# A change to a kernel

A Trainium2 kernel in raw Bass. Each change is traced through the code before it is run; then its result is given, and at the end why.

## The inputs

From the reference program:

~~~python
kernel_name = 'mk_prb_d1_jaxref_r8_0bf9f9'
~~~

The reference program's inputs, by name, type and shape:

~~~text
L0_attn_hidden_states: float32 [2, 1024, 512]
L0_attn_W_in: float32 [2048, 512]
L0_attn_conv_w: float32 [1024, 4]
L0_attn_conv_b: float32 [1024]
L0_attn_Wx: float32 [64, 1024]
L0_attn_dt_ln_w: float32 [32]
L0_attn_b_ln_w: float32 [16]
L0_attn_c_ln_w: float32 [16]
L0_attn_Wdt: float32 [1024, 32]
L0_attn_dt_bias: float32 [1024]
L0_attn_A: float32 [1024, 16]
L0_attn_D_param: float32 [1024]
L0_attn_W_out: float32 [512, 1024]
L0_ffn_qweight_gu: uint32 [64, 2752]
L0_ffn_qzeros_gu: uint32 [4, 344]
L0_ffn_scales_gu: float32 [4, 2752]
L0_ffn_g_idx_gu: int32 [512]
L0_ffn_qweight_down: uint32 [172, 512]
L0_ffn_qzeros_down: uint32 [10, 64]
L0_ffn_scales_down: float32 [10, 512]
L0_ffn_g_idx_down: int32 [1376]
~~~

## The kernel

This version passes the check below. Parts that the changes do not touch are left out, as marked.

~~~python
from contextlib import ExitStack
import concourse.bass as bass
from concourse import mybir
ALU = mybir.AluOpType
ACT = mybir.ActivationFunctionType
F32 = mybir.dt.float32
F32R = mybir.dt.float32r
U32 = mybir.dt.uint32
I32 = mybir.dt.int32
P = 128
T = 512
HID = 512
KT = HID // P
D = 1024
NC = D // P
# ... lines 16 to 29 left out
STEPS = NC * SPC
FIRST = 0
NA, NBR = 3, 3
# ... lines 33 to 35 left out
HEAD = 8
EXP_LEAD = 2
POOL_LAG = 3
SUM_LAG = 3
# ... lines 40 to 44 left out
EARLY = -10
DTZ_STEP = [13 * q - 4 for q in range(1, NC // 2)]
ROWS_STEP = 60
LOAD_X_STEP = 10
LN_STEP = 30
# ... lines 50 to 58 left out
def since(slots, s):
    return next(d for d in range(1, STEPS) if slots[s - d] == slots[s])
# ... lines 61 to 67 left out
def items(s):
# ... lines 69 to 72 left out
    order += [("xt", t) for t in at(XT_STEP, s)]
    order += [("u", c) for c in at(U_STEP, s)]
    if s == MS_STEP:
        order.append(("ms", 0))
    if s == DTZ0_STEP:
        order += [("dtz", 0), ("dtz", 1)]
    order += [("wout", c) for c in at(WOUT_STEP, s)]
    if s - STEPS >= EARLY:
        order += block_items(s - STEPS)
    return order
ITERATION = [*range(HEAD, STEPS), *range(HEAD)]
ALL_ITEMS = [x for s in ITERATION for x in items(s)]
AHEAD = {x for s in range(EARLY, HEAD) for x in block_items(s)} | {("wout", NC - 1)}
E_ORDER = [x for s in range(EARLY, STEPS) for x in block_items(s) if x[0] != "up"]
PSUM_ORDER = [x for x in ALL_ITEMS if x[0] not in ("down", "wout")]
RING_A = [x for x in ALL_ITEMS if x[0] in ("gate", "u", "wout")]
# ... lines 89 to 94 stand in the diff
UNIT |= {("g", j): 3 * NC + 2 * j for j in range(NF)}
UNIT |= {("up", j): 3 * NC + 2 * j + 1 for j in range(NF)}
UNIT |= {("down", j): 3 * NC + 2 * NF + j for j in range(NF)}
UNITS = len(UNIT)
KIND = {n: kind for kind, n in UNIT.items()}
VEC_LINKS = 110
ACT_LINKS = 4
def build(nc, x, W_in, conv_w, conv_b, Wx, dt_ln_w, b_ln_w, c_ln_w, Wdt, dt_bias, A, D_param, W_out,
          qw_gu, qz_gu, sc_gu, idx_gu, qw_d, qz_d, sc_d, idx_d, consts, out):
# ... lines 104 to 110 stand in the diff
    ctx = ExitStack()
    with ctx:
        def sb(name, shape, dt=F32):
            return ctx.enter_context(nc.sbuf_tensor(name, shape, dt))
        def sem(name):
            return ctx.enter_context(nc.semaphore(name))
        units = nc.dram_tensor("weight_units", [UNITS, P, 2 * T], F32, kind="Internal").ap()
        bc_dram = nc.dram_tensor("bc_rows", [2 * N, T], F32, kind="Internal").ap()
        bc_all = sb("bc_all", [P, 2 * N * T])
        B_bc = bc_all[:, 0:N * T].rearrange("p (n t) -> p n t", n=N)
        C_bc = bc_all[:, N * T:2 * N * T].rearrange("p (n t) -> p n t", n=N)
        ring_a = sb("ring_a", [P, NA, 2, T], F32R)
        ring_b = sb("ring_b", [P, NBR, 2, T], F32R)
        ssm = sb("ssm", [P, (NDA + NHB) * PAIR * T])
        dA = ssm[:, 0:NDA * PAIR * T].rearrange("p (b k t) -> p b k t", b=NDA, k=PAIR)
        hb = ssm[:, NDA * PAIR * T:].rearrange("p (b k t) -> p b k t", b=NHB, k=PAIR)
        xT = sb("xT", [P, 2, KT, T], F32R)
# ... lines 128 to 133 left out
        y_hl = sb("y_hl", [P, 2, T], F32R)
        u_raw = sb("u_raw", [P, NCV, T + HALO])
        conv = sb("conv", [P, NCV, T])
        e_cg = sb("e_cg", [P, T])
        sp_l = sb("sp_l", [P, 2, T])
        delta = sb("delta", [P, 4, T])
        du = sb("du", [P, 2, T])
        ud = sb("ud", [P, 2, T])
        xdn = sb("xdn", [P, T])
        WxT = sb("WxT", [P, NC, XP])
        WdtT = sb("WdtT", [P, D])
        A_sb = sb("A_sb", [P, NC, N])
        cst = sb("cst", [P, consts.shape[1]])
        ident = cst[:, 0:P]
        mean_m = cst[:, P:2 * P]
        row_col = cst[:, 2 * P:2 * P + 1]
# ... lines 150 to 156 stand in the diff
        dtb = sb("dtb", [P, NC])
        dpar = sb("dpar", [P, NC])
        lnw = sb("lnw", [P, 1])
        carry = sb("carry", [P, NC * N])
        halo = sb("halo", [P, NC, HALO])
        st6 = sb("st6", [P, KT, 6])
        mv = sb("mv", [P, KT, 2])
        rstd = sb("rstd", [P, KT])
        nmr = sb("nmr", [P, KT])
        ps = ctx.enter_context(nc.psum_tensor("ps", [P, 8, T], F32))
        acc = ps[:, 0:4, :]
        PB = [ps[:, 4, :], ps[:, 5, :]]
        Y = ps[:, 6, :]
        M = ps[:, 7, :]
        const_full = sem("const_full"); vec_full = sem("vec_full")
        zeroed = sem("zeroed")
# ... lines 173 to 187 left out
        bc_stored = sem("bc_stored")
# ... lines 189 to 197 left out
        cv_ready = sem("cv_ready"); ue_ready = sem("ue_ready"); u_ready = sem("u_ready")
        sq_ready = sem("sq_ready"); xdn_ready = sem("xdn_ready")
        rows_full = sem("rows_full"); rows_added = sem("rows_added"); rows_left = sem("rows_left")
# ... lines 201 to 210 left out
        def wait(eng, semaphore, count):
            if not (isinstance(count, int) and count <= 0):
                eng.wait_ge(semaphore, count)
        def iteration(i, kind):
            back = kind in AHEAD
            return (0, -1) if i is None else (i, -back)
        def psum_at(i, shift, kind):
            pos = PSUM_ORDER.index(kind)
            bank, size = pos % 2, len(PSUM_ORDER)
            per = len(range(bank, size, 2))
            prologue = len([k for k in range(PSUM_PRE, size) if k % 2 == bank])
            return (bank, size * i + (size * shift + size - PSUM_PRE + pos + 1),
                    per * i + (per * shift + prologue + pos // 2 + 1))
        def psum_use(i, kind):
            return psum_at(*iteration(i, kind), kind)
        def psum_free(eng, i, kind):
            bank, _, nth = psum_use(i, kind)
            wait(eng, p_read[bank], nth - 1)
        def fill(ring, pre, slots, i, shift, kind):
# ... lines 230 to 236 stand in the diff
                eng.wait_ge(a_full[slot], 16 * times)
                return ring_a, slot
            slot, times = fill(RING_B, B_PRE, NBR, *iteration(i, kind), kind)
            eng.wait_ge(b_full[slot], 16 * times)
            return ring_b, slot
        WORDS = 2 * F * KT
        win_tiles = [ssm[:, 0:NC * HID].rearrange("p (r h) -> p r h", r=NC), u]
        words = bc_all[:, 0:WORDS].bitcast(U32).rearrange("p (k f) -> p k f", k=KT)
        wout_nat = bc_all[:, WORDS:WORDS + HID // P * D].rearrange("p (f d) -> p f d", f=HID // P)
        dword_tiles = [u, wout_nat[:, 0:HID // P, 0:HID]]
        dwords = [dword_tiles[j // NC][:, j % NC, :].bitcast(U32) for j in range(NF)]
        didx = u_raw[:].rearrange("p b t -> p (b t)")[0:G_D, 0:F]
        sc_raw = ssm[0:G_GU, 0:2 * F]
        z_int = ssm[0:G_GU, 2 * F:4 * F].bitcast(U32)
        qz_raw = ssm[0:G_GU, 4 * F:4 * F + F // 4].bitcast(U32)
        gidx = ffn_e[0:G_GU, :]
# ... lines 253 to 272 left out
        def unit_view(tile, n):
            kind, k = KIND[n]
            if kind in ("g", "up") and width(k) < P:
                return tile.rearrange("p a (k f) -> p a k f", k=KT)[:, :, :, 0:width(k)]
# ... lines 277 to 281 left out
        def unit_used(sp, i, shift, kind):
            if kind[0] == "down":
                wait(sp, down_done, NF * i + (NF * shift + kind[1] + 1))
            elif kind == ("wout", NC - 1):
                wait(sp, wout_done, chunk_no(i, NC * shift + NC - 1))
            elif kind[0] == "wout":
                wait(sp, wout_done, chunk_no(i, NC * shift + kind[1]))
            else:
                wait(sp, p_full, psum_at(i, shift, kind)[1])
        def load_down_words(sp):
            full = F // P
            for r in range(8):
                for tile, lo, hi in ((dword_tiles[0], 0, NC), (dword_tiles[1], NC, full)):
                    sp.dma_start(tile[r:P:8, 0:hi - lo, :].bitcast(U32),
                                 qw_d[P // 8 * lo:P // 8 * hi, :].rearrange("(j w) f -> w j f", w=P // 8)
                                 ).then_inc(dwords_full, 16)
                sp.dma_start(dwords[full][r:F - full * P:8, :], qw_d[P // 8 * full:, :]).then_inc(dwords_full, 16)
        def out_project(pe, into_acc, i, c):
            _, slot = unit_slot(pe, i, ("wout", c % NC))
            pe.wait_ge(yl_ready, chunk_no(i, c))
            into_acc(ring_a, slot, P, y_hl, wout_done, last_of_block=c == -1)
        block = ctx.enter_context(nc.Block())
        @block.sync
        def _(sp):
            def load_x(m, block_no):
                for t in range(KT):
                    sp.dma_start(lnx[t], x_tok[block_no, t]).then_inc(ln_full, 16)
            win_v = W_in.rearrange("(r p) h -> p r h", p=P)
            sp.dma_start(cst[:], consts).then_inc(const_full, 16)
            sp.dma_start(win_tiles[0], win_v[:, 0:NC, :]).then_inc(win_full[0], 16)
            sp.dma_start(u[:], win_v[:, NC:2 * NC, :]).then_inc(win_full[1], 16)
            sp.dma_start(wout_nat, W_out.rearrange("(f p) d -> p f d", p=P)).then_inc(wout_full, 16)
            load_x(FIRST, 0)
            for n in range(UNITS):
                if n == NC:
                    sp.wait_ge(prep_mm, NC)
                    sp.dma_start(sc_raw, sc_gu).then_inc(scale_full, 16)
                    sp.dma_start(qz_raw, qz_gu).then_inc(scale_full, 16)
                    for r in range(8):
                        sp.dma_start(words[r:P:8, :, :],
                                     qw_gu.rearrange("(k w) f -> w k f", k=KT)).then_inc(words_full, 16)
                if n == DEQ + 1:
                    sp.wait_ge(prep_mm, DEQ)
                    load_down_words(sp)
                sp.wait_ge(prep_lo, n + 1)
                sp.dma_start(unit_dram(n), unit_view(stage[n % STAGES].bitcast(F32), n)).then_inc(stored[n % STAGES], 16)
            for k in range(STAGES):
                sp.wait_ge(stored[k], 16 * len(range(k, UNITS, STAGES)))
            def load(i, shift, kind):
                ring, pre, slots, tile, full = ((RING_A, A_PRE, NA, ring_a, a_full) if kind in RING_A
# ... lines 332 to 337 stand in the diff
                    unit_used(sp, i, shift - (before < 0), ring[before])
                sp.dma_start(unit_view(tile[:, pos % slots].bitcast(F32), n), unit_dram(n)).then_inc(
                    full[pos % slots], 16)
            for kind in ALL_ITEMS[ALL_ITEMS.index(("u", 0)):]:
                if kind in UNIT:
                    load(0, -1, kind)
            for kind in RING_A[-NA:]:
# ... lines 345 to 363 stand in the diff
                for k, (a, b) in enumerate(((0, 0), (0, 1), (1, 0))):
                    last = nc.tensor.matmul(psum, stat(a), mov(b), start=start and k == 0, stop=stop and k == 2,
                                            skip_group_check=True)
                return last
            pe.wait_ge(const_full, 16)
            pe.wait_ge(wsmall_full, 32)
            for c in range(NC):
                last = nc.tensor.transpose(ps[:, 4, c * XP:(c + 1) * XP], wx_nat[:, c * P:(c + 1) * P],
                                           ident[0:XP, 0:XP])
            for c in range(NC):
                last = nc.tensor.transpose(ps[0:R, 5 + c // 4, c % 4 * P:(c % 4 + 1) * P], wdt_nat[:, c, :], ident)
            last.then_inc(small_t, 1)
            for n in range(UNITS):
                kind, k = KIND[n]
                if n in (0, NC):
                    pe.wait_ge(win_full[n // NC], 16)
# ... lines 380 to 392 left out
                for f in range(KT):
# ... lines 394 to 396 left out
                    elif kind == "wout":
                        last = nc.tensor.transpose(bank, wout_nat[:, f, k * P:(k + 1) * P], ident)
                    elif kind in ("g", "up"):
# ... lines 400 to 413 left out
            def project(i, kind, bank, w):
                ring, slot = unit_slot(pe, i, kind)
                psum_free(pe, i, kind)
                for f in range(KT):
                    last = parts3(PB[bank][0:w, :], lambda a: ring[:, slot, a, f * P:f * P + w],
                                  lambda b: xT[:, b, f, :], f == 0, f == KT - 1)
                last.then_inc(p_full, 1)
            def into_acc(ring, slot, rows, hl, done, first=False, last_of_block=False):
                for t in range(KT):
                    last = parts3(acc[:, t, :], lambda a: hl[0:rows, a, t * P:(t + 1) * P],
                                  lambda b: ring[0:rows, slot, b, :], first, last_of_block)
                last.then_inc(done, 1)
            def transposes(i, t):
# ... lines 427 to 429 left out
                for f in range(KT):
                    last = nc.tensor.transpose(PB[bank][:, f * P:(f + 1) * P], lnx[t][:, f * P:(f + 1) * P], ident)
                last.then_inc(p_full, 1)
            def x_project(m, c):
                if c == 0:
                    wait(pe, xdn_ready, m)
                pe.wait_ge(u_ready, NC * m + (c + 1))
# ... lines 437 to 453 left out
            def state_sum(i, s):
                c, g = divmod(s, SPC)
                if PREADD[s]:
                    pe.wait_ge(pair_added, added_no(i, s))
                else:
                    pe.wait_ge(p_done, step_no(i, s))
                if g == 0:
                    pe.wait_ge(y_added, chunk_no(i, c - 1))
                pairs = 1 if PREADD[s] else PAIR
                for k in range(pairs):
                    last = nc.tensor.matmul(Y, ident, dA[:, DA_SLOT[s], k, :], start=(g == 0 and k == 0),
                                            stop=(g == SPC - 1 and k == pairs - 1), skip_group_check=True)
                last.then_inc(nsum_done, 1)
            def mlp(i, s):
                for kind in block_items(s):
                    bank, _, _ = psum_use(i, kind)
                    project(i, kind, bank, width(kind[1]) if kind[0] in ("g", "up") else P)
            def front(i, m, s):
                for t in at(XT_STEP, s):
                    if t == 0:
                        pe.wait_ge(ln_norm, m + 1)
                    transposes(i, t)
                for c in at(U_STEP, s):
                    if c == 0:
                        pe.wait_ge(xt_ready, KT * m + KT)
                    bank, _, _ = psum_use(i, ("u", c))
                    project(i, ("u", c), bank, P)
                for c in at(WX_STEP, s):
                    x_project(m, c)
                if s == MS_STEP:
                    mean_squares(i, m)
# ... lines 485 to 491 stand in the diff
                for k in (0, 1):
                    for q in at(DTZ_STEP, s - k):
                        delta_rows(i, 2 * q + 2 + k, None)
                for j in at(DOWN_STEP, s):
                    _, slot = unit_slot(pe, i, ("down", j))
                    pe.wait_ge(hl_ready, NF * i + (j + 1))
# ... lines 498 to 511 stand in the diff
                if s - STEPS >= EARLY:
# ... lines 513 to 523 stand in the diff
            def link(ins, i):
                links[i is not None] += 1
                ins.then_inc(act_link, 1)
                n = links[i is not None]
                act.wait_ge(act_link, n if i is None else ACT_LINKS * i + (links[0] + n))
            act.dma_start(wx_nat, Wx).then_inc(wsmall_full, 16)
            act.dma_start(wdt_nat, Wdt.rearrange("(c p) r -> p c r", p=P)).then_inc(wsmall_full, 16)
            act.dma_start(gidx.bitcast(I32), idx_gu.unsqueeze(0).broadcast_to([G_GU, HID])).then_inc(scale_full, 16)
            act.dma_start(didx.bitcast(I32), idx_d.unsqueeze(0).broadcast_to([G_D, F])).then_inc(dscale_full, 16)
            act.dma_start(dsc_raw, sc_d).then_inc(dscale_full, 16)
            act.dma_start(dqz_raw, qz_d).then_inc(dscale_full, 16)
            act.dma_start(cw[:], conv_w.rearrange("(c p) k -> p c k", p=P)).then_inc(vec_full, 16)
            for tile, vec in ((cb, conv_b), (dtb, dt_bias), (dpar, D_param)):
                act.dma_start(tile[:], vec.rearrange("(c p) -> p c", p=P),
                              allow_slow_non_contiguous=True).then_inc(vec_full, 16)
            act.dma_start(A_sb[:], A.rearrange("(c p) n -> p c n", p=P)).then_inc(vec_full, 16)
            for lo, hi, vec in ((0, R, dt_ln_w), (R, R + N, b_ln_w), (R + N, XP, c_ln_w)):
# ... lines 541 to 545 left out
            def layer_norm(m):
                act.wait_ge(ln_stats, m + 1)
                for t in range(KT):
# ... lines 549 to 566 left out
            act.sem_inc(rows_left, 16)
            def x_high(i, t):
                bank, full, _ = psum_use(i, ("xt", t))
                act.wait_ge(p_full, full)
                nc.scalar.copy(xT[:, 0, :, t * P:(t + 1) * P],
                               PB[bank].rearrange("p (k t) -> p k t", k=KT)).then_inc(xh_ready, 1)
            def u_evacuate(i, m, c):
                bank, full, _ = psum_use(i, ("u", c))
                act.wait_ge(p_full, full)
                if m is not FIRST or c >= NCV:
                    act.wait_ge(u_ready, NC * m + (c - NCV + 1))
# ... lines 578 to 580 left out
            def u_tanh(m, c):
                act.wait_ge(cv_ready, NC * m + (c + 1))
                if m is not FIRST or c >= 1:
                    act.wait_ge(u_ready, NC * m + c)
# ... lines 585 to 595 left out
            def store_bc(m):
                act.wait_ge(xdn_ready, m + 1)
                act.dma_start(bc_dram, xdn[R:XP, :]).then_inc(bc_stored, 16)
# ... lines 599 to 607 left out
            def softplus(i, q):
# ... lines 609 to 611 left out
                link(nc.scalar.activation(sp_l[:], sp_l[:], ACT.Exp, scale=-1.0), i)
                nc.scalar.activation(sp_l[:], sp_l[:], ACT.Ln, bias=1.0).then_inc(sp_ready, 1)
            def skip(i, c):
                act.wait_ge(yl_ready, chunk_no(i, c - 2))
                act.wait_ge(u_ready, NC * i + (c + 1))
                nc.scalar.activation(ud[:, c % 2, :], u[:, c % NC, :], ACT.Copy,
                                     scale=dpar[:, c % NC:c % NC + 1]).then_inc(ud_ready, 1)
            def y_high(i, c):
                act.wait_ge(y_gated, chunk_no(i, c))
                act.wait_ge(wout_done, chunk_no(i, c - 1))
                nc.scalar.copy(y_hl[:, 0, :], ud[:, c % 2, :]).then_inc(yh_ready, 1)
# ... lines 623 to 631 left out
            def rows_leave(i):
                for t in range(KT):
                    act.wait_ge(rows_added, KT * i + (t + 1))
                    act.dma_start(out_tok[loop_block[0], t], lnx[t]).then_inc(rows_left, 16)
# ... lines 636 to 644 left out
            def tanh_buffer_free(i, kind):
                pos = E_ORDER.index(kind)
                before, n = E_ORDER[pos - 1]
                if before == "g":
                    wait(act, h_ready, NF * i + (n + 1 - NF * (pos == 0)))
                else:
                    act.wait_ge(gate_ready, chunk_no(i, n - NC * (pos == 0)))
# ... lines 652 to 678 left out
            def front(i, m, s):
                for t in at(XT_STEP, s - 1):
                    x_high(i, t)
                for c in at(U_STEP, s - 1):
                    u_evacuate(i, m, c)
                for c in at(U_STEP, s - 3):
                    u_tanh(m, c)
                if s == MS_STEP:
                    squares(m)
                    root_mean(i, m)
                if s == DTZ0_STEP:
                    store_bc(m)
                if s == DTZ0_STEP + 1:
                    softplus_in(i, 0, NC // 2 * m, NC * m - 2)
                    softplus_in(i, 1, NC // 2 * m, NC * m - 2)
                    softplus(i, 0)
                if s == DTZ0_STEP + 2:
# ... lines 696 to 712 stand in the diff
                    for q in at(DTZ_STEP, s - 1 - k):
# ... lines 714 to 724 stand in the diff
            for k in range(STAGES):
                act.wait_ge(stored[k], 16 * len(range(k, UNITS, STAGES)))
            for s in range(XT_STEP[0], STEPS):
                front(None, FIRST, s)
                if s - STEPS >= EARLY:
                    mlp(0, s - STEPS)
            skip(0, 0)
            for s in range(EXP_LEAD):
                decay(0, s)
# ... lines 734 to 749 stand in the diff
                nc.gpsimd.memset(tile.bitcast(F32), 0.0).then_inc(zeroed, 1)
            def rsqrt_var(m):
                pool.wait_ge(ln_var, m + 1)
                nc.gpsimd.tensor_tensor(rstd[:], rstd[:], minus_half.broadcast_to([P, KT]),
                                        ALU.pow).then_inc(ln_pow, 1)
            rsqrt_var(FIRST)
            for n in range(DEQ, UNITS):
                pool.wait_ge(prep_hi, n + 1)
                nc.gpsimd.tensor_tensor(unit_view(stage[n % STAGES][:, 1:2, :], n),
                                        unit_view(w_deq[n % 2].rearrange("p (a t) -> p a t", a=1), n),
                                        unit_view(stage[n % STAGES][:, 0:1, :], n).bitcast(F32),
                                        ALU.subtract).then_inc(prep_lo, 1)
            pool.sem_inc(dbu_done, STEPS)
            pool.sem_inc(yl_ready, NC)
            def y_low(i, c):
                pool.wait_ge(yh_ready, chunk_no(i, c))
                nc.gpsimd.tensor_tensor(y_hl[:, 1, :], ud[:, c % 2, :], y_hl[:, 0, :].bitcast(F32),
                                        ALU.subtract).then_inc(yl_ready, 1)
            def mlp(i, s):
                for j in at(HIGH_STEP, s - 1):
                    w = width(j)
                    pool.wait_ge(hh_ready, NF * i + (j + 1))
                    nc.gpsimd.tensor_tensor(h_hl[0:w, 1, :], ffn_u[0:w, :], h_hl[0:w, 0, :].bitcast(F32),
                                            ALU.subtract).then_inc(hl_ready, 1)
            def pair_sum(i, s):
                if PREADD[s]:
# ... lines 776 to 782 stand in the diff
                if c == 0:
                    pool.wait_ge(bb_full[g], 16 * (i + 1))
                pool.wait_ge(p_done, step_no(i, s - since(HB_SLOT, s)))
                nc.gpsimd.tensor_tensor(hb[:, HB_SLOT[s], :, :], B_bc[:, g * PAIR:(g + 1) * PAIR, :],
                                        du[:, c % 2, :].unsqueeze(1).broadcast_to([P, PAIR, T]),
                                        ALU.mult).then_inc(dbu_done, 1)
                if not first or s >= POOL_LAG:
                    pair_sum(i, s - POOL_LAG)
# ... lines 791 to 809 stand in the diff
            def link(ins, i=None):
                links[i is not None] += 1
                ins.then_inc(vec_link, 1)
                n = links[i is not None]
                dve.wait_ge(vec_link, n if i is None else VEC_LINKS * i + (links[0] + n))
            def group_rows(idx, groups, tmp, pick_rows, n, parts):
                link(nc.vector.tensor_scalar(tmp, idx.bitcast(I32), 0.0, float(groups), ALU.is_lt, ALU.mult))
                link(nc.vector.tensor_tensor(tmp, tmp, idx.bitcast(I32), ALU.add))
                link(nc.vector.tensor_scalar(tmp, tmp, 0.0, float(groups - 1), ALU.max, ALU.min))
                for lo in range(parts):
                    link(nc.vector.tensor_scalar(pick_rows[LOW * lo:LOW * lo + groups, :], tmp,
                                                 row_col[0:groups, :], None, ALU.is_equal))
            def scale_rows(raw, zero_words, zeros, groups, parts, rows):
                zv = zeros.rearrange("g (w k) -> g w k", k=8)
                for k in range(8):
                    last = nc.vector.tensor_scalar(zv[:, :, k], zero_words, 4 * k, 15, ALU.logical_shift_right,
                                                   ALU.bitwise_and)
                link(last)
                nc.vector.tensor_scalar(rows[0:groups, :], zeros, 1.0, None, ALU.add)
                link(nc.vector.tensor_copy(parts[0:groups, :], raw))
# ... lines 830 to 832 left out
            link(nc.vector.tensor_copy(shift[:], row_col))
            link(nc.vector.tensor_scalar(shift[:], shift[:], 7, 2, ALU.bitwise_and, ALU.logical_shift_left))
# ... lines 835 to 839 left out
            def ln_statistics(i, m):
                dve.wait_ge(ln_full, 16 * KT * (m + 1))
                for t in range(KT):
                    last = nc.vector.bn_stats(st6[:, t, :], lnx[t])
                link(last, i)
                nc.vector.memset(rstd[:], 0.0)
                for t in range(KT):
                    last = nc.vector.bn_aggr(mv[:, t, :], st6[:, t, :])
                link(last, i)
# ... lines 849 to 859 left out
            link(nc.vector.tensor_scalar(cb[:], cb[:], 0.5, None, ALU.mult))
# ... lines 861 to 866 left out
            for n in range(DEQ, UNITS):
# ... lines 868 to 878 left out
                else:
# ... lines 880 to 883 left out
                    wi, Z, S, W = (t.rearrange("p (k f) -> p k f", k=KT)[:, :, 0:w] for t in
# ... lines 885 to 887 left out
                link(nc.vector.tensor_scalar(wi, src, shift[0:rows, :], 15, ALU.logical_shift_right,
                                             ALU.bitwise_and))
                dve.wait_ge(prep_mm, n + 1)
                link(nc.vector.tensor_tensor(wi.bitcast(F32), wi, Z, ALU.subtract))
# ... lines 892 to 904 left out
            dve.sem_inc(rows_added, KT)
            def x_low(i, t):
                bank, _, _ = psum_use(i, ("xt", t))
                m_count = (t + 1) if i is None else KT * i + (KT + t + 1)
                dve.wait_ge(xh_ready, m_count)
                nc.vector.tensor_tensor(xT[:, 1, :, t * P:(t + 1) * P],
                                        PB[bank].rearrange("p (k t) -> p k t", k=KT),
                                        xT[:, 0, :, t * P:(t + 1) * P].bitcast(F32), ALU.subtract
                                        ).then_inc(p_read[bank], 1)
                if t == KT - 1:
                    for b in range(2):
                        _, _, read = psum_use(i, ("xt", KT - 2 + b))
                        dve.wait_ge(p_read[psum_use(i, ("xt", KT - 2 + b))[0]], read)
                    dve.sem_inc(xt_ready, KT)
            def taps(i, m, c):
                bank, _, read = psum_use(i, ("u", c))
                dve.wait_ge(p_read[bank], read)
                link(nc.vector.tensor_scalar(u_raw[:, c % NCV, 0:HALO], halo[:, c, :],
                                             limit(lim0, m), limit(lim0 + nlim, m),
                                             ALU.min, ALU.max), i)
                nc.vector.tensor_copy(halo[:, c, :], u_raw[:, c % NCV, T:T + HALO])
                for k in range(TAPS - 1):
                    ins = nc.vector.scalar_tensor_tensor(conv[:, c % NCV, :], u_raw[:, c % NCV, k:k + T],
                                                         cw[:, c, k:k + 1], conv[:, c % NCV, :], ALU.mult, ALU.add)
                    if k < TAPS - 2:
                        link(ins, i)
                ins.then_inc(cv_ready, 1)
            def u_silu(i, m, c):
# ... lines 933 to 935 left out
                nc.vector.scalar_tensor_tensor(u[:, c, :], e_cg[:], 1.0, conv[:, c % NCV, :], ALU.add,
                                               ALU.mult).then_inc(u_ready, 1)
            def norm_rows(i, m):
                bank, _, read = psum_use(i, ("ms", 0))
                dve.wait_ge(p_read[bank], read)
                if m is not FIRST:
                    dve.wait_ge(bc_stored, 16 * m)
                link(nc.vector.reciprocal(sp_l[0:XP, 0, :], sp_l[0:XP, 0, :]), i)
# ... lines 944 to 949 left out
            def du_rows(c, chunks, pairs):
# ... lines 951 to 953 left out
                dve.wait_ge(u_ready, chunks + 1)
                nc.vector.tensor_tensor(du[:, c % 2, :], delta[:, c % 4, :], u[:, c, :],
                                        ALU.mult).then_inc(du_ready, 1)
            def keep_state(i, s):
                c, g = divmod(s % STEPS, SPC)
                dve.wait_ge(scan_done, step_no(i, s))
                n = c * N + g * PAIR
                return nc.vector.tensor_copy(carry[:, n:n + PAIR], hb[:, HB_SLOT[s], :, T - 1])
            def times_c(i, s):
                c, g = divmod(s, SPC)
                if c == 0:
                    dve.wait_ge(cb_full[g], 16 * (i + 1))
                nc.vector.tensor_tensor(dA[:, DA_SLOT[s], :, :], hb[:, HB_SLOT[s], :, :],
                                        C_bc[:, g * PAIR:(g + 1) * PAIR, :], ALU.mult).then_inc(p_done, 1)
            loop_block = [None]
            def mlp(i, s):
                for j in at(UP_STEP, s - 1):
# ... lines 971 to 974 left out
                    link(nc.vector.scalar_tensor_tensor(ffn_g[0:w, :], ffn_e[0:w, :], 1.0, ffn_g[0:w, :],
                                                        ALU.add, ALU.mult), loop_block[0])
# ... lines 977 to 990 left out
                if s == MS_STEP + 1:
                    norm_rows(i, m)
                if s == DTZ0_STEP + 2:
                    delta_pair(NC // 2 * m)
                if s == STEPS - 1:
                    du_rows(0, NC * m, NC // 2 * m)
            def add_rows(i):
                dve.wait_ge(rows_full, 16 * KT * i)
                dve.wait_ge(wout_done, chunk_no(i, -1))
                for t in range(KT):
                    nc.vector.tensor_tensor(lnx[t], acc[:, t, :], lnx[t], ALU.add).then_inc(rows_added, 1)
            def gated_y(i, c):
                dve.wait_ge(nsum_done, step_no(i, SPC * (c + 1) - 1))
                dve.wait_ge(ud_ready, chunk_no(i, c))
                dve.wait_ge(gate_ready, chunk_no(i, c))
                nc.vector.tensor_tensor(ud[:, c % 2, :], Y, ud[:, c % 2, :], ALU.add).then_inc(y_added, 1)
# ... lines 1007 to 1013 stand in the diff
                    states = carry[:, c * N:(c + 1) * N]
                    link(nc.vector.tensor_scalar(states, states, limit(lim0, i), limit(lim0 + nlim, i), ALU.min,
                                                 ALU.max), loop)
                if g == 3 and not (first and c == 0):
                    gated_y(i, c - 1)
                dve.wait_ge(exp_done, step_no(i, s))
                dve.wait_ge(dbu_done, step_no(i, s))
                before = not first or s >= 1
                for k in range(PAIR):
                    if k == 1 and before:
                        keep_state(i, s - 1).then_inc(vec_link, 1)
                        links[loop is not None] += 1
                        mark = links[loop is not None]
                    n = c * N + g * PAIR + k
                    last = nc.vector.tensor_tensor_scan(hb[:, HB_SLOT[s], k, :], dA[:, DA_SLOT[s], k, :],
                                                        hb[:, HB_SLOT[s], k, :], carry[:, n:n + 1],
                                                        ALU.mult, ALU.add)
                last.then_inc(scan_done, 1)
                if before:
                    dve.wait_ge(vec_link, mark if loop is None else VEC_LINKS * loop + (links[0] + mark))
                    times_c(i, s - 1)
                mlp(i, s)
                for q in at(DTZ_STEP, s - 4):
# ... lines 1037 to 1051 stand in the diff
                if s - STEPS >= EARLY:
# ... lines 1053 to 1059 stand in the diff
                    step(i, s)
# ... lines 1061 to 1066 stand in the diff
        "L0_ffn_g_idx_gu", "L0_ffn_qweight_down", "L0_ffn_qzeros_down", "L0_ffn_scales_down",
        "L0_ffn_g_idx_down"]
def constants(batch, length):
    import numpy as np
    per = length // T
    blocks = batch * per
# ... lines 1073 to 1079 stand in the diff
    return np.concatenate(cols, axis=1)
def kernel(**inputs):
    import concourse.bacc as bacc
    import numpy as np
    from concourse.bass_utils import run_bass_kernel_spmd
    nc = bacc.Bacc("TRN2", target_bir_lowering=False, num_devices=1, dynamic_dma_scratch_size=1024)
    arrays, args = {}, []
    for name in _INS:
        a = np.ascontiguousarray(inputs[name])
        arrays[name] = a
        args.append(nc.dram_tensor(name, a.shape, mybir.dt.from_np(a.dtype), kind="ExternalInput").ap())
    shape = arrays[_INS[0]].shape
    arrays["consts"] = constants(shape[0], shape[1])
    args.append(nc.dram_tensor("consts", arrays["consts"].shape, F32, kind="ExternalInput").ap())
    args.append(nc.dram_tensor("out", shape, F32, kind="ExternalOutput").ap())
    build(nc, *args)
    r = run_bass_kernel_spmd(nc, [arrays], core_ids=[0])
    return r.results[0]["out"]
~~~

## The check

Each version is built for the chip and then run in the instruction-level simulator with its race detector on. The run must end, and the outputs must be finite and agree with the reference within bounds. A version can fail by a data race, a semaphore race, a deadlock, NaN or inf, wrong values, a read of memory that it has not written, or a refusal by the build. The simulator fills memory that was never written with NaN and refuses most reads of bytes that still belong to an earlier tile.

## Change 1, to the kernel above

~~~diff
--- before.py
+++ after.py
@@ -89,6 +89,7 @@
 RING_B = [x for x in ALL_ITEMS if x[0] in ("g", "up", "down")]
 PSUM_PRE = PSUM_ORDER.index(("xt", 0))
 A_PRE, B_PRE = RING_A.index(("u", 0)), RING_B.index(("g", 0))
+FOR_NEXT = {x for x in ALL_ITEMS if x[0] == "u" or x in AHEAD and x[0] != "wout"}
 UNIT = {("u", c): c for c in range(NC)}
 UNIT |= {("gate", c): NC + c for c in range(NC)}
 UNIT |= {("wout", c): 2 * NC + c for c in range(NC)}
@@ -104,7 +105,8 @@
     tokens = x.shape[0] * x.shape[1]
     BLOCKS = tokens // T
     PER_SEQ = x.shape[1] // T
-    assert BLOCKS > 0
+    LAST = BLOCKS - 1
+    assert LAST > 0
     assert len(RING_A) % NA == 0 and len(RING_B) % NBR == 0 and len(set(ALL_ITEMS)) == len(ALL_ITEMS)
     x_tok = x.rearrange("b (k t p) h -> (b k) t p h", p=P, t=T // P)
     out_tok = out.rearrange("b (k t p) h -> (b k) t p h", p=P, t=T // P)
@@ -150,7 +152,7 @@
         minus_half = cst[:, 2 * P + 1:2 * P + 2]
         eps_rms = cst[:, 2 * P + 2:2 * P + 3]
         lim0 = 2 * P + 3
-        nlim = BLOCKS + 1
+        nlim = BLOCKS
         shift = sb("shift", [P, 1], U32)
         cw = sb("cw", [P, NC, TAPS])
         cb = sb("cb", [P, NC])
@@ -230,7 +232,9 @@
             pos = ring.index(kind)
             per = len(ring) // slots
             prologue = len([k for k in range(pre, len(ring)) if k % slots == pos % slots])
-            return pos % slots, per * i + (per * shift + prologue + pos // slots + 1)
+            left_out = (len([k for k in range(pos % slots, pos, slots) if ring[k] in FOR_NEXT])
+                        if isinstance(i, int) and i + shift == LAST else 0)
+            return pos % slots, per * i + (per * shift + prologue + pos // slots + 1 - left_out)
         def unit_slot(eng, i, kind):
             if kind in RING_A:
                 slot, times = fill(RING_A, A_PRE, NA, *iteration(i, kind), kind)
@@ -332,6 +336,8 @@
                                                 else (RING_B, B_PRE, NBR, ring_b, b_full))
                 pos, n = ring.index(kind), UNIT[kind]
                 before = pos - slots
+                while isinstance(i, int) and i + shift == LAST and before >= 0 and ring[before] in FOR_NEXT:
+                    before -= slots
                 if shift and ring[before][0] == "wout" and before >= pre:
                     sp.wait_ge(full[pos % slots], 16 * fill(ring, pre, slots, 0, -1, ring[before])[1])
                 elif not (shift and before < pre):
@@ -345,19 +351,21 @@
                 if kind[0] == "wout":
                     slot, times = fill(RING_A, A_PRE, NA, 0, -1, kind)
                     sp.wait_ge(a_full[slot], 16 * times)
-            with sp.Fori(0, BLOCKS) as i:
+            def iteration_loads(i, final=False):
                 for s in ITERATION:
                     if s == ROWS_STEP:
                         sp.wait_ge(u_ready, NC * i + 2 * NC)
                         for t in range(KT):
                             sp.dma_start(lnx[t], x_tok[i, t]).then_inc(rows_full, 16)
-                    if s == LOAD_X_STEP:
-                        following = sp.snap((i + 1) % BLOCKS)
+                    if s == LOAD_X_STEP and not final:
                         sp.wait_ge(rows_left, 16 * KT * i + 16)
-                        load_x(i + 1, following)
+                        load_x(i + 1, i + 1)
                     for kind in items(s):
-                        if kind in UNIT:
+                        if kind in UNIT and not (final and kind in FOR_NEXT):
                             load(i, 0, kind)
+            with sp.Fori(0, LAST) as i:
+                iteration_loads(i)
+            iteration_loads(LAST, True)
         @block.tensor
         def _(pe):
             def parts3(psum, stat, mov, start, stop):
@@ -485,7 +493,7 @@
                 if s == DTZ0_STEP:
                     delta_rows(i, 0, m)
                     delta_rows(i, 1, m)
-            def step(i, s, first=False):
+            def step(i, s, first=False, final=False):
                 if not first or s >= SUM_LAG:
                     state_sum(i, s - SUM_LAG)
                 mlp(i, s)
@@ -498,14 +506,14 @@
                     if j == 0:
                         pe.wait_ge(rows_added, KT * i + KT)
                     into_acc(ring_b, slot, width(j), h_hl, down_done, first=j == 0)
-                if s >= HEAD:
+                if s >= HEAD and not final:
                     front(i, i + 1, s)
                 for c in at(WOUT_STEP, s):
                     if c < NC - 1:
                         out_project(pe, into_acc, i, c)
                     elif not first:
                         out_project(pe, into_acc, i, -1)
-                if s - STEPS >= EARLY:
+                if s - STEPS >= EARLY and not final:
                     mlp(i + 1, s - STEPS)
             for s in range(XT_STEP[0], STEPS):
                 front(None, FIRST, s)
@@ -513,11 +521,16 @@
                     mlp(0, s - STEPS)
             for s in range(HEAD):
                 step(0, s, True)
-            with pe.Fori(0, BLOCKS) as i:
+            with pe.Fori(0, LAST) as i:
                 for s in range(HEAD, STEPS):
                     step(i, s)
                 for s in range(HEAD):
                     step(i + 1, s)
+            for s in range(HEAD, STEPS):
+                step(LAST, s, final=True)
+            for s in range(STEPS - SUM_LAG, STEPS):
+                state_sum(LAST, s)
+            out_project(pe, into_acc, BLOCKS, -1)
         @block.scalar
         def _(act):
             links = [0, 0, 0]
@@ -696,17 +709,17 @@
                     act.wait_ge(bc_stored, 16 * (m + 1))
                     rows(m, 0)
                     rows(m, 1)
-            def step(i, s, first=False):
+            def step(i, s, first=False, final=False):
                 c, g = divmod(s, SPC)
                 if s + 2 < SPC:
                     rows(i, s + 2)
                 if s + EXP_LEAD < STEPS:
                     decay(i, s + EXP_LEAD)
-                else:
+                elif not final:
                     decay(i + 1, s + EXP_LEAD - STEPS)
                 if g == 4 and not (first and c == 0):
                     y_high(i, c - 1)
-                if g == 6:
+                if g == 6 and not (final and c == NC - 1):
                     skip(i, c + 1)
                 mlp(i, s)
                 for k in (0, 1):
@@ -714,11 +727,11 @@
                         softplus_in(i, 2 * q + 2 + k, NC // 2 * i + (q + 1), NC * i + max(2 * q, 1))
                 for q in at(DTZ_STEP, s - 3):
                     softplus(i, q + 1)
-                if s == LN_STEP + 2:
+                if s == LN_STEP + 2 and not final:
                     layer_norm(i + 1)
-                if s >= HEAD:
+                if s >= HEAD and not final:
                     front(i, i + 1, s)
-                if s - STEPS >= EARLY:
+                if s - STEPS >= EARLY and not final:
                     mlp(i + 1, s - STEPS)
                 if s == HEAD - 1 and not first:
                     rows_leave(i)
@@ -734,16 +747,21 @@
             loop_block = [None]
             for s in range(HEAD):
                 step(0, s, True)
-            with act.Fori(0, BLOCKS) as i:
+            with act.Fori(0, LAST) as i:
                 links[1] = 0
                 loop_block[0] = i
                 for s in range(HEAD, STEPS):
                     step(i, s)
                 for s in range(HEAD):
                     step(i + 1, s)
+            assert links[1] == ACT_LINKS, links
+            links[1], loop_block[0] = 0, LAST
+            for s in range(HEAD, STEPS):
+                step(LAST, s, final=True)
+            y_high(BLOCKS, -1)
+            rows_leave(BLOCKS)
             act.wait_ge(rows_left, 16 * KT * BLOCKS + 16)
-            act.wait_ge(bc_stored, 16 * (BLOCKS + 1))
-            assert links[1] == ACT_LINKS, links
+            act.wait_ge(bc_stored, 16 * BLOCKS)
         @block.gpsimd
         def _(pool):
             for tile in (sc_parts, z_rows, pick, dsc_parts, dz_rows, dpick, WdtT[:], xdn[:], carry[:], halo[:]):
@@ -776,7 +794,7 @@
                     pool.wait_ge(p_done, step_no(i, s))
                     nc.gpsimd.tensor_tensor(dA[:, DA_SLOT[s], 0, :], dA[:, DA_SLOT[s], 0, :], dA[:, DA_SLOT[s], 1, :],
                                             ALU.add).then_inc(pair_added, 1)
-            def step(i, s, first=False):
+            def step(i, s, first=False, final=False):
                 c, g = divmod(s, SPC)
                 if g == 0:
                     pool.wait_ge(du_ready, NC * i + (c + 1))
@@ -791,19 +809,24 @@
                 if g == 5 and not (first and c == 0):
                     y_low(i, c - 1)
                 mlp(i, s)
-                if s == LN_STEP + 1:
+                if s == LN_STEP + 1 and not final:
                     rsqrt_var(i + 1)
-                if s - STEPS >= EARLY:
+                if s - STEPS >= EARLY and not final:
                     mlp(i + 1, s - STEPS)
             for s in range(EARLY, 0):
                 mlp(0, s)
             for s in range(HEAD):
                 step(0, s, True)
-            with pool.Fori(0, BLOCKS) as i:
+            with pool.Fori(0, LAST) as i:
                 for s in range(HEAD, STEPS):
                     step(i, s)
                 for s in range(HEAD):
                     step(i + 1, s)
+            for s in range(HEAD, STEPS):
+                step(LAST, s, final=True)
+            for s in range(STEPS - POOL_LAG, STEPS):
+                pair_sum(LAST, s)
+            y_low(BLOCKS, -1)
         @block.vector
         def _(dve):
             links = [0, 0]
@@ -1007,7 +1030,7 @@
                 dve.wait_ge(y_added, chunk_no(i, c))
                 nc.vector.tensor_tensor(ud[:, c % 2, :], ud[:, c % 2, :], gate[:, c % NGATE, :],
                                         ALU.mult).then_inc(y_gated, 1)
-            def step(i, s, first=False):
+            def step(i, s, first=False, final=False):
                 loop = None if first else loop_block[0]
                 c, g = divmod(s, SPC)
                 if g == 0:
@@ -1037,15 +1060,15 @@
                     delta_pair(NC // 2 * i + (q + 1), q + 1)
                 if g == 5 and c < NC - 1:
                     du_rows(c + 1, NC * i + (c + 1), NC // 2 * i + (c + 1) // 2)
-                if s == LN_STEP:
+                if s == LN_STEP and not final:
                     ln_statistics(i, i + 1)
-                if s == LN_STEP + 2:
+                if s == LN_STEP + 2 and not final:
                     ln_bias(i + 1)
                 if s == HEAD - 1 and not first:
                     add_rows(i)
-                if s >= HEAD:
+                if s >= HEAD and not final:
                     front(i, i + 1, s)
-                if s - STEPS >= EARLY:
+                if s - STEPS >= EARLY and not final:
                     mlp(i + 1, s - STEPS)
             for s in range(XT_STEP[0], STEPS):
                 front(None, FIRST, s)
@@ -1053,7 +1076,7 @@
                     mlp(0, s - STEPS)
             for s in range(HEAD):
                 step(0, s, True)
-            with dve.Fori(0, BLOCKS) as i:
+            with dve.Fori(0, LAST) as i:
                 links[1] = 0
                 loop_block[0] = i
                 for s in range(HEAD, STEPS):
@@ -1061,6 +1084,13 @@
                 for s in range(HEAD):
                     step(i + 1, s)
             assert links[1] == VEC_LINKS, links
+            links[1], loop_block[0] = 0, LAST
+            for s in range(HEAD, STEPS):
+                step(LAST, s, final=True)
+            link(keep_state(LAST, STEPS - 1), LAST)
+            times_c(LAST, STEPS - 1)
+            gated_y(BLOCKS, -1)
+            add_rows(BLOCKS)
 _INS = ["L0_attn_hidden_states", "L0_attn_W_in", "L0_attn_conv_w", "L0_attn_conv_b", "L0_attn_Wx",
         "L0_attn_dt_ln_w", "L0_attn_b_ln_w", "L0_attn_c_ln_w", "L0_attn_Wdt", "L0_attn_dt_bias", "L0_attn_A",
         "L0_attn_D_param", "L0_attn_W_out", "L0_ffn_qweight_gu", "L0_ffn_qzeros_gu", "L0_ffn_scales_gu",
@@ -1073,7 +1103,7 @@
     mean = np.zeros((P, P), np.float32)
     for lo, hi in ((0, R), (R, R + N), (R + N, XP)):
         mean[lo:hi, lo:hi] = 1.0 / (hi - lo)
-    limits = [0.0 if m % per == 0 else 3.0e38 for m in range(blocks + 1)]
+    limits = [0.0 if m % per == 0 else 3.0e38 for m in range(blocks)]
     cols = [np.eye(P, dtype=np.float32), mean, np.arange(P, dtype=np.float32)[:, None],
             np.full((P, 1), -0.5, np.float32), np.full((P, 1), EPS_RMS, np.float32)]
     cols += [np.tile(np.array([v], np.float32), (P, 1)) for v in limits + [-v for v in limits]]
~~~

### Trace

1. The diff, hunk by hunk.
- `FOR_NEXT`: a set holding the "u" items and the items of `AHEAD` other than "wout".
- `LAST = BLOCKS - 1`, and the assert becomes `LAST > 0`.
- `nlim` and `limits`: one column fewer for each sign in `cst`.
- `fill`: subtracts `left_out` from the fill count of the last block (`a_full`, `b_full`).
- `load`: `before` skips `FOR_NEXT` entries in the last block.
- SP: the loop body becomes `iteration_loads(i, final)`. The loop runs `LAST` trips and one final call follows. `load_x` and the `FOR_NEXT` loads are dropped when final.
- PE: `final` drops `front` and the early `mlp(i + 1, ..)`. The tail is `state_sum` three times and `out_project(BLOCKS, -1)`.
- ACT: `final` drops `decay(i + 1)`, `skip` of chunk NC, `layer_norm`, `front` and the early mlp. The tail is `y_high`, `rows_leave`; the `bc_stored` wait becomes `16 * BLOCKS`.
- Pool: drops `rsqrt_var` and the early mlp. The tail is three `pair_sum` and `y_low`.
- DVE: drops `ln_statistics`, `ln_bias`, `front` and the early mlp. The tail is `keep_state`, `times_c`, `gated_y`, `add_rows`.

2. Limits columns. `limit(lim0, m)` and `limit(lim0 + nlim, m)` are read with m up to LAST in `taps`, since m = i + 1 with i at most LAST - 1, and with i up to LAST in the DVE step. Both `limits` and `nlim` become BLOCKS long, so the negated half begins at `lim0 + BLOCKS` on both sides. The layouts match.

3. PSUM counts. Question: `psum_at` has no `left_out`, so does any item of the final pass stand after a skipped one? `PSUM_PRE = PSUM_ORDER.index(("xt", 0))`, and `prologue` counts every item from there on as already run before the loop. The prologue runs only `front(None, FIRST, s)` and `mlp(0, s - STEPS)`, then the head. So the tail of PSUM_ORDER can hold next-block items only, and the items kept in the final pass lie before `xt`. The p_full and p_read counts hold.

4. Ring counts. In the final call i = LAST is an int and shift is 0, so `i + shift == LAST`. For a "wout" after the u loads, `left_out` counts skipped items in the same slot, `range(pos % slots, pos, slots)`. The producer's `before` walks back over skipped items directly ahead in the same slot. If `before` goes negative, `unit_used(sp, i, shift - (before < 0), ring[before])` names the same slot in the preceding full iteration, since `len(RING_A) % NA == 0`. The consumer `out_project(pe, into_acc, BLOCKS, -1)` goes through `iteration(BLOCKS, ("wout", NC-1))` = (BLOCKS, -1), whose sum is LAST, so it gets the same correction. Producer and consumer agree.

5. SP in the final call: the remaining waits. The body has, unguarded by `final`:
`if s == ROWS_STEP:` / `sp.wait_ge(u_ready, NC * i + 2 * NC)`, then KT loads of `lnx[t]` with `rows_full`.
ROWS_STEP is 60 and lies in ITERATION, as the block's rows are loaded only there. With i = LAST the wait asks for NC*LAST + 2*NC = NC*BLOCKS + NC; for BLOCKS = 2 and NC = 8 that is 24.

6. Who increments `u_ready`? The printed increment is in `u_silu`: `ALU.mult).then_inc(u_ready, 1)`, once for each chunk of u. Does the count begin at zero? The other waits answer: `x_project` waits `NC * m + (c + 1)` before reading chunk c of block m, `du_rows` waits `chunks + 1` with chunks = NC*m, and `u_tanh` waits `NC * m + c` only when m is not FIRST or c >= 1. So block m's chunks are counts NC*m + 1 to NC*(m + 1), with no advance credit. A hidden credit would leave those reads unprotected.

7. Run the count for BLOCKS = 2, LAST = 1. The prologue's `front(None, FIRST, s)` gives 8. Trip i = 0 runs `front(0, 1, s)` and gives 8 more, making 16; SP's wait in that trip is 0 + 16 = 16, met. The final pass has `if s >= HEAD and not final: front(i, i + 1, s)` on DVE, so no u chunk is made. The count stays at 16 while SP waits for 24. For general BLOCKS the count stops at NC*BLOCKS, and the last wait lies NC above it.

8. Could something else bring the missing NC? The DVE tail is printed whole: `step(LAST, s, final=True)`, `keep_state`, `times_c`, `gated_y`, `add_rows`. The `step` calls run `mlp`, `delta_pair`, `du_rows`, which only waits on u_ready, and `taps`/`u_silu` belong to the front. On ACT, `u_evacuate` and `u_tanh` are in its `front`, also skipped, and PE skips the u projections, for which SP drops the loads too. No printed line supplies the increments. In the old kernel a dummy block BLOCKS ran its front in the last trip and met this wait.

9. Consequences. SP stops at step 60 of its final call. The rows of block LAST are not loaded and any "wout" load after that point in ITERATION is not issued. DVE's `add_rows(BLOCKS)` waits `rows_full >= 16 * KT * BLOCKS`, which is short by 16*KT. ACT's `rows_leave(BLOCKS)` waits on `rows_added`, and ACT after it on `rows_left`. Engines wait with nothing to release them. The Trainium skill's page on debugging hangs names an unsatisfiable semaphore wait as a cause of a kernel hang.

10. Remaining places. `rows_left`: final skips `load_x` and its wait; ACT's closing wait of `16 * KT * BLOCKS + 16` matches the one-off `sem_inc(rows_left, 16)` plus KT stores for each block. `bc_stored`: one store in the prologue and LAST in the loop make 16*BLOCKS, as the new wait asks. PE's `state_sum(LAST, STEPS-3..)` pairs with Pool's three `pair_sum` and DVE's `times_c(LAST, STEPS - 1)`. `y_high(BLOCKS, -1)`, `y_low(BLOCKS, -1)` and `gated_y(BLOCKS, -1)` follow the head's `c - 1` calls with c = 0. The final link counts wait on `VEC_LINKS * LAST + links[0] + mark`; the links in skipped parts sit late, some of them in left-out lines, so that point stays open but does not matter for the verdict.

11. Weighing. Rings, PSUM order, limits and tails hold together as far as they can be seen. The one unguarded line, the `u_ready` wait at ROWS_STEP, asks for u chunks of a block that no longer runs, on every schedule. No memory conflict is seen ahead of it. The forecast is a hang in the peeled last block.

Verdict before the run: it deadlocks (chance of passing: 4 in 100).

### Result

The version deadlocked.

~~~text
DeadlockException: Deadlock detected!
simulate(): machine quiescent with 6 timeline(s) still parked — deadlock:
  The program has branches, so an instruction said to be still to come may never run.
  Core 0: SP is stuck at I-620 (DMACopy, kernel.py:359): u_ready (Sem180) is 32 and must be >= 40. Everything found on this core that adds to it has run; DVE I-7683 (TensorScalarPtr, kernel.py:959) is the last in program order.
  Core 0: PL is stuck at I-6012 (TensorTensor, kernel.py:784): yh_ready (Sem163) is 39 and must be >= 40. ACT I-5151 (TensorCopy, kernel.py:635) would add 1, but comes 1 instruction after I-5150, where ACT is stuck.
  Core 0: PE is stuck at I-3366 (EventSemaphore, just before kernel.py:373): a_full0 (Sem124) is 512 and must be >= 528. SP I-625 (DMACopy, kernel.py:345) would add 16, but comes 4 instructions after I-620, where SP is stuck.
  Core 0: ACT is stuck at I-5150 (EventSemaphore, just before kernel.py:635): y_gated (Sem162) is 39 and must be >= 40. DVE I-8589 (TensorTensor, kernel.py:1031) would add 1, but comes 2 instructions after I-8586, where DVE is stuck.
  Core 0: DVE is stuck at I-8586 (EventSemaphore, just before kernel.py:1029): nsum_done (Sem139) is 316 and must be >= 320. PE I-3380 (Matmult, kernel.py:472) would add 1, but comes 13 instructions after I-3366, where PE is stuck; 3 more instructions would add to it.
~~~

## Trying a fix

Steps 5 to 9 found it: SP asks u_ready for 24 + 16 = 40 (BLOCKS = 4), and it stays at 32. The final pass needs `rows_left` instead: with `load_x` skipped, nothing else keeps the `lnx[t]` loads behind the stores of `rows_leave(LAST)`.

~~~diff
--- before.py
+++ after.py
@@ -355,5 +355,8 @@
                 for s in ITERATION:
                     if s == ROWS_STEP:
-                        sp.wait_ge(u_ready, NC * i + 2 * NC)
+                        if final:
+                            sp.wait_ge(rows_left, 16 * KT * i + 16)
+                        else:
+                            sp.wait_ge(u_ready, NC * i + 2 * NC)
                         for t in range(KT):
                             sp.dma_start(lnx[t], x_tok[i, t]).then_inc(rows_full, 16)
~~~

By SP's final pass `rows_leave` has run LAST times, so `rows_left` reaches 16 * KT * LAST + 16 without help from SP's later loads. The stores have then read `lnx`, and the transposes of block LAST ended before the preceding rows load. SP goes on to the last "wout" loads, which frees PE, DVE, ACT and Pool. The remaining risk is a fault in the peeled tail or the last ring counts, hidden until now; both recount well. Chance of passing: 88 in 100.

The patched version passed the check.

The pass confirms that the final SP pass can get through and that the ring counts and tails it reaches hold in the simulator; no chip ran the patched version. The patch cures the fault: the block still runs peeled, and the new wait adds no more order than `lnx` needs. It gives up no part of the change. That a bare removal of the old wait would race was argued from the code; no run tested it. The printed code shows no second place to mend.

## Why change 1 failed

A wait for at least a count is met only once increments adding up to that count have arrived.

Before the change, a dummy following block ran its front in the last trip and supplied the missing eight. The buffer was protected twice there: `rows_left` before `load_x` kept the previous block's output stores ahead of the reuse of `lnx`, and `u_ready` kept the following block's transposes ahead of the row loads. In the final pass only the first need is left. A chip would hang as well (not run): the Trainium skill's page on debugging hangs lists unsatisfiable semaphore waits as a cause.

The trace in hindsight. The forecast was right, by the real cause; steps 5 to 8 decided it and hold. Step 6 argued from the other waits that no credit existed, and the printed 32 confirms it.

Step 9's waits in `add_rows` and `rows_leave` are real but were not reached: DVE stopped in `gated_y` and ACT in `y_high`, because PE first lacked a ring fill. Step 10 noted that the final pass skips `load_x` and its wait and checked only the count, not that this wait also protected `lnx`; the patched version puts that order back.

The link counts that step 10 left open are settled: DVE passed `link(keep_state(LAST, STEPS - 1), LAST)` to reach its last `gated_y`, and the patched version passes with those lines unchanged. The remark that the skipped links sit late is not right for `ln_statistics`, which links at `LN_STEP`, step 30, ahead of links that are kept. The counts hold because `link` counts only the links that are emitted, and `links[1]` is reset to 0 before the final pass.

To carry over. When a last iteration is peeled and its work for the following block is removed, check each wait that stays for increments that came from the removed work. Then find which event really frees the buffer that the wait protected.
